# A change to a kernel

A Trainium2 kernel in raw Bass. Each change is traced through the code before it is run; then its result is given, and at the end why.

## The inputs

From the reference program:

~~~python
kernel_name = 'mk_adaln_d2_jaxref_r8_e86b7f'
~~~

The reference program's inputs, by name, type and shape:

~~~text
L0_attn_x: float32 [8, 1024, 128]
L0_attn_Wq: float32 [512, 128]
L0_attn_Wk: float32 [512, 128]
L0_attn_Wv: float32 [1024, 128]
L0_ffn_w_q: float32 [128, 2048]
L0_ffn_bn_gamma: float32 [2048]
L0_ffn_bn_beta: float32 [2048]
L0_ffn_keys: float32 [8, 32, 2, 128]
L0_ffn_down_embed: float32 [1024, 128]
L0_ffn_up_embed: float32 [1024, 128]
L0_c: float32 [8, 128]
L0_wmod: float32 [128, 768]
L1_attn_W_qkva: float32 [384, 128]
L1_attn_gamma: float32 [128]
L1_ffn_W_r: float32 [128, 128]
L1_ffn_W_k: float32 [128, 128]
L1_ffn_W_v: float32 [128, 128]
L1_ffn_mu_r: float32 [128]
L1_ffn_mu_k: float32 [128]
L1_c: float32 [8, 128]
L1_wmod: float32 [128, 768]
~~~

## The kernel

This version passes the check below. Parts that the changes do not touch are left out, as marked.

~~~python
from contextlib import ExitStack
import concourse.bass as bass
from concourse import mybir
P = 128
B, N, D = 8, 1024, 128
TB = N // P
TT = B * TB
H, R = 8, 64
G = 16
NK, TOPK = 32, 8
LAG, DEEP = 5, 8
ROW_STEPS = (4, 5, 6, 7, 8, 9, 11, 12)
OUT_0, OUT_1, WEIGHTS, MAXIMA = 2, 9, 13, 14
LOW_LAG = 2
LN_EPS, BN_EPS, NORM_EPS = 1e-5, 1e-5, 1e-12
HALF = N // 2
ROOT_D = float(D) ** 0.5
# ... lines 18 to 26 left out
def spread(ap, axis, count):
    ap = ap.unsqueeze(axis)
    shape = list(ap.shape)
    shape[axis] = count
    return ap.broadcast_to(shape)
class Chain:
    def __init__(self, eng, sem, base):
        self.eng, self.sem, self.base, self.n = eng, sem, base, 0
# ... lines 35 to 40 left out
    def after(self, n):
        self.eng.wait_ge(self.sem, self.base + n)
def build_attention(nc, x_dram, cT, wmod, w_qk, wv, xt, last_gate, ones, ident, ident_dram, half_neg, bank2, ring, obank, x_scratch, spare, wmod_sb, tile_sum, scales, table_loads):
    with ExitStack() as ctx:
        def sb(name, shape, dt=F32):
            return ctx.enter_context(nc.sbuf_tensor(name, shape, dt))
        def sem(name):
            return ctx.enter_context(nc.semaphore(name))
# ... lines 49 to 65 left out
        mean_var = sb("mean_var", [P, TB, 2])
# ... lines 67 to 136 left out
        turns = sem("turns")
# ... lines 138 to 227 left out
        def _(pool):
            for s in primed:
                nc.gpsimd.sem_inc(s, 1)
            pool.wait_ge(consts, 4)
            def turn_of(b):
                nc.gpsimd.sem_inc(turns, 1)
                nc.gpsimd.tensor_copy(turn_now[:], turns_m[:, b, :]).then_inc(turn_ready, 1)
            def values_of(b, i):
                nc.gpsimd.sem_inc(turns, 1)
                nc.gpsimd.tensor_copy(x1_h[:, i, :], x1_next[:, i, :]).then_inc(x1_h_ready, 1)
                pool.wait_ge(x1_h_ready, TB * b + i + 1)
                nc.gpsimd.tensor_tensor(x1_l[:, i, :], x1_next[:, i, :], x1_h[:, i, :].bitcast(F32), ALU.subtract).then_inc(x1_l_ready, 1)
# ... lines 240 to 246 left out
            def bias_terms():
                pool.wait_ge(table_loaded, 16 * len(table_loads))
                pool.wait_ge(w_ready, B * H + 1)
                nc.gpsimd.sem_inc(turns, 1)
                nc.gpsimd.tensor_tensor(bias_of, keysT, spread(scales[:, 1, :], 2, NK), ALU.mult).then_inc(bias_ready, 1)
            def second_k(g, h):
# ... lines 253 to 255 left out
                nc.gpsimd.sem_inc(turns, 1)
                nc.gpsimd.tensor_copy(k_h1[h % 2][0:R, :], k_hl[h % 2][0:R, :].bitcast(F32)).then_inc(k2_ready, 1)
            def low_part(g, s):
                i = s % DEEP
                pool.wait_ge(st_free[s % 4], 4 * g + s // 4 + 2)
                nc.gpsimd.sem_inc(turns, 1)
                nc.gpsimd.tensor_tensor(probs_l[:, i, :], probs[:, s % 4, :], probs_h[:, i, :].bitcast(F32), ALU.subtract).then_inc(low_ready, 1)
# ... lines 263 to 300 left out
        def _(act):
            def wait_full(b, at):
                act.wait_ge(ring_full[bank_of(at)], filled(at))
            def turned_h(b, ahead):
                for k in range(2):
                    at = located(b, "t", ahead, k)
                    wait_full(b, at)
                    for dst, ready in ((hT_h, hT_h_ready), (hT_f, hT_f_ready)):
                        nc.scalar.activation(dst[:, k * HALF:(k + 1) * HALF], ring[bank_of(at)][:], ACT.Identity,
                                             bias=first_cols[:, 0, b + ahead:b + ahead + 1], scale=first_cols[:, 1, b + ahead:b + ahead + 1]).then_inc(ready, 1)
            def q_and_k(b, h):
# ... lines 312 to 314 left out
                for k in range(2):
# ... lines 316 to 319 left out
                    nc.scalar.activation(q_hh[s][0:R, cols], bank[0:R, :], ACT.Copy).then_inc(hi_ready, 1)
                    nc.scalar.activation(k_hl[s][0:R, cols], bank[R:P, :], ACT.Copy).then_inc(hi_ready, 1)
                    nc.scalar.activation(q_hh[s][R:P, cols], bank[0:R, :], ACT.Copy).then_inc(hi_ready, 1)
            def output_weights(b, h):
# ... lines 324 to 327 left out
                nc.scalar.activation(w_out[h % 2][:, 0:D], ring[bank_of(at)][:, 0:D], ACT.Copy).then_inc(w_ready, 1)
            def sums_out(b, h, half):
# ... lines 330 to 333 left out
                nc.scalar.activation(sums[half][:], obank[half][:], ACT.Copy).then_inc(sum_read, 1)
            def negated_max(b, h):
                for k in range(2):
                    at = located(b, "r", h, k)
                    wait_full(b, at)
                    nc.scalar.activation(q_lm[h % 2][R:R + 1, k * HALF:(k + 1) * HALF], ring[bank_of(at)][0:1, :], ACT.Copy, scale=-1.0).then_inc(neg_ready, 1)
# ... lines 340 to 367 left out
            nc.scalar.activation(silu[:, 0], c_sb[:], ACT.Exp, scale=-1.0).then_inc(exp_done, 1)
# ... lines 369 to 379 left out
        def _(dve):
# ... lines 381 to 387 left out
            def moments_of(b, half):
                for t in range(4 * half, 4 * half + 4):
                    last = nc.vector.bn_stats(moments[:, t], xt[:, b * TB + t])
                return last
            def variance(link):
                for t in range(TB):
                    last = nc.vector.bn_aggr(mean_var[:, t], moments[:, t])
                link(last)
                nc.vector.tensor_scalar(var[:], mean_var[:, :, 1], LN_EPS, None, ALU.add).then_inc(var_ready, 1)
            def normed(b, half, dst):
                for t in range(4 * half, 4 * half + 4):
                    last = nc.vector.tensor_scalar(dst[:, t], xt[:, b * TB + t], mean_var[:, t, 0:1], rstd[:, t:t + 1], ALU.subtract, ALU.mult)
# ... lines 400 to 441 left out
            def last_moments(link, half):
# ... lines 443 to 446 left out
                for t in range(4 * half, 4 * half + 4):
                    last = nc.vector.bn_aggr(mean_var[:, t], moments[:, t])
                link(last)
                nc.vector.tensor_scalar(var[:, four], mean_var[:, four, 1], LN_EPS, None, ALU.add).then_inc(var_ready, 1)
# ... lines 451 to 489 left out
            def q_and_k(b, h):
# ... lines 491 to 493 left out
                for k in range(2):
# ... lines 495 to 497 left out
                    nc.vector.tensor_tensor(q_lm[s][0:R, cols], bank[0:R, :], q_hh[s][0:R, cols].bitcast(F32), ALU.subtract).then_inc(lo_ready, 1)
                    nc.vector.tensor_tensor(k_hl[s][R:P, cols], bank[R:P, :], k_hl[s][0:R, cols].bitcast(F32), ALU.subtract).then_inc(lo_ready, 1)
            def fine_h(b):
                for k in range(2):
# ... lines 502 to 504 left out
                    nc.vector.tensor_tensor(hT_l[:, cols], hT_f[:, cols], hT_h[:, cols].bitcast(F32), ALU.subtract).then_inc(hT_l_ready, 1)
# ... lines 506 to 582 left out
            nc.vector.tensor_tensor(w_qk_l[:], w_qk_sb[:], w_qk_h[:].bitcast(F32), ALU.subtract).then_inc(w_split, 1)
# ... lines 584 to 739 left out
def build_product_key_table(nc, a, h2, ones, half_neg, banks, bank2, w_eff, sim_bias, three_ones, neg_mean, tile_sum, spare, wmod_sb, scales,
# ... lines 741 to 743 left out
    with ExitStack() as ctx:
        def sb(name, shape, dt=F32):
            return ctx.enter_context(nc.sbuf_tensor(name, shape, dt))
        def sem(name):
            return ctx.enter_context(nc.semaphore(name))
# ... lines 749 to 774 left out
        bias, gram = bank2[0][:, 512:512 + G * NK], bank2[1][:, 0:D]
# ... lines 776 to 783 left out
        def _(act):
            nc.scalar.activation(bias_sb[:], bias[0:96], ACT.Copy).then_inc(bias_out, 1)
            nc.scalar.activation(sim_bias[:], bias[0:96], ACT.Copy).then_inc(bias_out, 1)
            act.wait_ge(sum_done, 2)
            nc.scalar.activation(neg_mean[:], banks[1][:, 0:1], ACT.Copy, scale=-1.0 / ntok).then_inc(mean_ready, 1)
            act.wait_ge(experts_loaded, 64)
            nc.scalar.activation(low_iota[:], count[:], ACT.Copy).then_inc(consts_made, 1)
            nc.scalar.activation(high_iota[:], count[:, 0:8], ACT.Copy).then_inc(consts_made, 1)
            for iota, ranks, at, first, n, step in ((early_iota, 7, 0, 1, 2, 1), (early_iota, 7, 2, 8, 2, 4), (late_iota, 5, 0, 3, 5, 1), (late_iota, 5, 5, 14, 1, 1),
                                                    (late_iota, 5, 6, 16, 4, 1), (late_iota, 5, 10, 9, 3, 1), (late_iota, 5, 13, 13, 2, 2)):
                nc.scalar.activation(iota[:, at:at + n, :], spread(count[:, first:first + (n - 1) * step + 1:step], 2, ranks * 2 * H), ACT.Copy).then_inc(consts_made, 1)
        @block.gpsimd
        def _(pool):
# ... lines 797 to 802 left out
            nc.gpsimd.tensor_tensor(bias_left[:, 0], bias_sb[:], sim_bias[:], ALU.subtract).then_inc(bias_parts, 1)
# ... lines 804 to 807 left out
            nc.gpsimd.tensor_tensor(bias_left[64:96, 1], bias_left[64:96, 0], sim_bias[64:96], ALU.subtract).then_inc(bias_parts, 1)
# ... lines 809 to 865 left out
PAIRS = TT // 2
STEPS_HOTS = 1
# ... lines 868 to 876 left out
def build_experts(nc, x2, x_scratch, hc, ident, ones, banks, wide, w_eff, sim_bias, three_ones, neg_mean, low_iota, high_iota, early_iota, late_iota, downT, up, hot_rule, gate0, half_neg, later_loads, lead):
    with ExitStack() as ctx:
        def sb(name, shape, dt=F32):
            return ctx.enter_context(nc.sbuf_tensor(name, shape, dt))
        def sem(name):
            return ctx.enter_context(nc.semaphore(name))
        low_hot = sb("low_hot", [P, P, P], F16)
        hcT = sb("hcT", [P, 2 * P])
        hT = sb("pk_hT", [P, 2 * P])
        act_g = sb("act_g", [P, 8, 2 * P])
        z = sb("z", [P, 8, 2, P])
        sims = sb("sims", [P, 2, 2, H, NK])
        top = sb("top", [P, 2, 2 * H, TOPK])
        top_i = sb("top_i", [P, 2, 2 * H, TOPK], U16)
        cand = sb("cand", [P, 2 * H, SLOTS])
        x_part = sb("x_part", [P, TOPK, 2 * H])
        y_part = sb("y_part", [P, TOPK, 2 * H])
        slot_ids = sb("slot_ids", [P, SLOTS - 1, 2 * H], F16)
        best = sb("best", [P, 2 * H, TOPK])
        best_i = sb("best_i", [P, TOPK, 2 * H], U16)
        early = sb("early_hot", [P, 4, 7, 2 * H], F16)
        late = sb("late_hot", [P, 15, 5, 2 * H], F16)
        chosen_u = sb("chosen_u", [P, 3, P], U32)
        to_turn = sb("to_turn", [P, 4, P], F16)
        shares = sb("shares", [P, P])
        ident_h = sb("ident_h", [P, P], F16)
        expd = sb("expd", [P, 2 * H, TOPK])
        tot = sb("tot", [P, 2, 2 * H])
        ids = sb("ids", [P, 2, P, 2], F16)
        parts = sb("parts", [P, 2, P, 2], F16)
        high_hot = sb("high_hot", [P, P, 8], F16)
        value_hot = sb("value_hot", [P, P, 2, 8], F16)
        low_less = sb("low_less", [P, P])
        codes = sb("codes", [CODES, PARTS, P], F16)
        c1, c1_dram, wmod1, wmod1_dram, mod_cols, shift_rows, scale_rows, spare_a, spare_b = lead
# ... lines 912 to 918 stand in the diff
        roots = sb("l1_roots", [P, 4])
        mod_in = sem("l1_mod_in")
# ... lines 921 to 928 stand in the diff
        h_ready = sem("l1_h4_ready")
        code_ready = sem("ex_code_ready")
        codes_made = sem("ex_codes_made")
        lows_full = sem("ex_lows_full")
        lows_read = sem("ex_lows_read")
        up_gated = sb("up_gated", [P, 8, D])
        gated_ready = sem("ex_gated")
        hc_stage = sb("hc_stage", [P, 2, D])
        stage_ready = sem("ex_stage")
        x_back = sem("ex_x_back")
        turns = sem("ex_turns")
        apart = sem("ex_apart")
        steps = sem("ex_steps")
        turned_h = sem("ex_turned_h")
        hcT_ready = sem("ex_hcT")
        hT_ready = sem("ex_hT")
        sims_full = sem("ex_sims_full")
        sims_read = sem("ex_sims_read")
        tops_ready = sem("ex_tops")
        found = sem("ex_found")
        id_parts = sem("ex_id_parts")
        cand_ready = sem("ex_cand")
        slots_ready = sem("ex_slots")
        less_max = sem("ex_less_max")
        best_ready = sem("ex_best")
        shares_ready = sem("ex_shares")
        coarse_share = sem("ex_coarse_share")
        ident_ready = sem("ex_ident")
        exp_done = sem("ex_exp")
# ... lines 958 to 969 left out
        out_read = sem("ex_out_read")
# ... lines 971 to 974 left out
        def _(sp):
            sp.dma_start(c1[:], c1_dram).then_inc(mod_in, 16)
            sp.dma_start(wmod1[:], wmod1_dram).then_inc(mod_in, 16)
            sp.dma_start(x2[:], x_scratch).then_inc(x_back, 16)
# ... lines 979 to 982 left out
        def _(act):
            def centred(u):
                act.wait_ge(turned_h, u + 1)
                nc.scalar.activation(hcT[:], h_bank[:, 0:2 * P], ACT.Identity, bias=neg_mean[:]).then_inc(hcT_ready, 1)
            def sims_out(u, q):
                act.wait_ge(sims_full, 2 * u + q + 1)
                nc.scalar.activation(sims[:, q].rearrange("p s h k -> p (s h k)"), sim_bank[q][:], ACT.Copy).then_inc(sims_read, 1)
            def front(u):
                centred(u)
                sims_out(u, 0)
                sims_out(u, 1)
            def uncentred(u):
                nc.scalar.activation(hT[:], h_bank[:, 0:2 * P], ACT.Copy).then_inc(hT_ready, 1)
            def float_ids(u):
                if not (isinstance(u, int) and u == 0):
                    act.wait_ge(slots_ready, 6 * u)
                act.wait_ge(found, u + 1)
                for dst, s, scale in ((x_part, 0, float(NK)), (y_part, 1, 1.0)):
                    nc.scalar.activation(dst[:], top_i[:, s].rearrange("p g k -> p k g"), ACT.Copy, scale=scale).then_inc(id_parts, 1)
# ... lines 1002 to 1004 left out
            def split_ids(u):
                act.wait_ge(split_ready, u + 1)
                if not (isinstance(u, int) and u == 0):
                    act.wait_ge(code_ready, 2 * PARTS * u)
                nc.scalar.activation(to_turn[:, 0:2, :], chosen_u[:, 1:3, :], ACT.Copy).then_inc(cast_done, 1)
                nc.scalar.activation(low_less[:], chosen_u[:, 1, :], ACT.Copy, bias=-127.0).then_inc(cast_done, 1)
            def coarse_shares(u):
                act.wait_ge(shares_ready, u + 1)
                nc.scalar.activation(to_turn[:, 2, :], shares[:], ACT.Copy, scale=W_SCALE).then_inc(coarse_share, 1)
            def turned_ids(u):
                act.wait_ge(turned, u + 1)
                nc.scalar.activation(ids[:, 0, 0:OWN], spread(turn_bank[:, 0:OWN], 2, 2), ACT.Copy).then_inc(ids_ready, 1)
                nc.scalar.activation(ids[:, 1], spread(turn_bank[:, 128:256], 2, 2), ACT.Copy).then_inc(ids_ready, 1)
                nc.scalar.activation(parts[:, 0], spread(turn_bank[:, 256:384], 2, 2), ACT.Copy).then_inc(parts_ready, 1)
                nc.scalar.activation(parts[:, 1], spread(turn_bank[:, 384:512], 2, 2), ACT.Copy).then_inc(parts_ready, 1)
            def activations(u, k):
                act.wait_ge(g_full, 2 * u + k + 1)
                nc.scalar.activation(act_g[:, 4 * k:4 * k + 4, :], wide[k][:].rearrange("p (e t) -> p e t", e=4),
                                     ACT.Gelu_apprx_tanh).then_inc(g_ready, 1)
            def lows(u, begin, end):
                for j in range(begin, end):
                    if j == 0 and not (isinstance(u, int) and u == 0):
                        act.wait_ge(w_full, 4 * u)
                    act.wait_ge(lows_full, BLOCKS * u + j + 1)
                    first = OWN + 4 * j
                    nc.scalar.activation(low_hot[:, first:first + 4, :], sim_bank[j % 2][:].rearrange("p (t m) -> p t m", t=4), ACT.Relu).then_inc(lows_read, 1)
            def middle(u, more):
                lows(u, 0, GELU_AT[0])
                activations(u, 0)
                lows(u, *GELU_AT)
                activations(u, 1)
                if more:
                    uncentred(u + 1)
                lows(u, GELU_AT[1], SUMS_AT)
            def back(u):
                act.wait_ge(out_full, u + 1)
                nc.scalar.activation(x2[:, bass.ds(2 * u, 2), :], turn_bank[:, 0:256].rearrange("p (q d) -> p q d", q=2), ACT.Copy).then_inc(out_read, 1)
            def modulation_rows():
                for n in range(2):
# ... lines 1044 to 1050 stand in the diff
                act.wait_ge(h_ready, u + 1)
# ... lines 1052 to 1089 stand in the diff
                sims_out(u + 2, 0)
                turned_ids(u + 1)
                sims_out(u + 2, 1)
                middle(u + 1, True)
                back(u)
                lows(u + 1, SUMS_AT, BLOCKS)
            nc.scalar.sem_inc(out_read, 1)
            front(0)
            uncentred(0)
            centred(1)
            act.wait_ge(mod_in, 32)
            nc.scalar.activation(silu[:, 0], c1[:], ACT.Exp, scale=-1.0).then_inc(silu_steps, 1)
            act.wait_ge(silu_steps, 4)
            nc.scalar.activation(silu_rows[:], spread(silu[:, 3], 2, P), ACT.Copy).then_inc(silu_steps, 1)
            float_ids(0)
            exponentials(0)
            modulation_rows()
            coarse_shares(0)
            split_ids(0)
            sims_out(1, 0)
            turned_ids(0)
            sims_out(1, 1)
            middle(0, True)
            lows(0, SUMS_AT, BLOCKS)
            for u in range(3):
                unit_of(u)
            with act.Fori(3, PAIRS - 2) as u:
                unit_of(u)
            float_ids(PAIRS - 1)
            exponentials(PAIRS - 1)
            unit_rows(PAIRS - 5)
            coarse_shares(PAIRS - 1)
            split_ids(PAIRS - 1)
            turned_ids(PAIRS - 1)
            middle(PAIRS - 1, False)
            back(PAIRS - 2)
            lows(PAIRS - 1, SUMS_AT, BLOCKS)
            back(PAIRS - 1)
        @block.vector
        def _(dve):
            def front(u, base):
                link = Chain(dve, steps, base)
                dve.wait_ge(sims_read, 2 * u + 2)
                nc.vector.sem_inc(apart, 1)
# ... lines 1134 to 1139 left out
                nc.vector.sem_inc(apart, 1)
# ... lines 1141 to 1146 left out
                nc.vector.sem_inc(apart, 1)
# ... lines 1148 to 1151 left out
                nc.vector.sem_inc(apart, 1)
# ... lines 1153 to 1164 left out
                nc.vector.sem_inc(apart, 1)
# ... lines 1166 to 1185 left out
                nc.vector.scalar_tensor_tensor(to_turn[:, 3, :], shares[:], W_SCALE, to_turn[:, 2, :], ALU.mult, ALU.subtract).then_inc(weights_ready, 1)
                return link.n
            def one_hots(u, base):
                link = Chain(dve, steps, base)
                dve.wait_ge(ids_ready, 2 * u + 1)
                nc.vector.tensor_tensor(low_hot[:, 0:OWN].rearrange("p t (m j) -> p t m j", j=2), spread(ids[:, 0, 0:OWN], 2, P // 2),
                                        spread(low_iota[:].rearrange("p (m j) -> p m j", j=2), 1, OWN), ALU.is_equal).then_inc(hots_ready, 1)
                dve.wait_ge(ids_ready, 2 * u + 2)
                nc.vector.tensor_tensor(high_hot[:].rearrange("p t (m j) -> p t m j", j=2), spread(ids[:, 1], 2, 4),
                                        spread(high_iota[:].rearrange("p (m j) -> p m j", j=2), 1, P), ALU.is_equal).then_inc(steps, 1)
                link.n += 1
                dve.wait_ge(parts_ready, 2 * u + 2)
                dve.wait_ge(steps, base + link.n)
                for part in range(2):
                    last = nc.vector.tensor_tensor(value_hot[:, :, part, :].rearrange("p t (m j) -> p t m j", j=2),
                                                   high_hot[:].rearrange("p t (m j) -> p t m j", j=2), spread(parts[:, part], 2, 4), ALU.mult)
                last.then_inc(hots_ready, 1)
                return link.n
            def weigh(u):
                dve.wait_ge(g_ready, 2 * u + 2)
                for k in range(2):
                    tok = slice(64 * k, 64 * k + 64)
                    dve.wait_ge(w_full, 4 * u + 2 * k + 2)
                    for q in range(2):
                        w = wide[q][:, 512 * k:512 * k + 512].rearrange("p (t e) -> p e t", e=8)
                        nc.vector.tensor_tensor(z[:, :, q, tok], w, act_g[:, :, q * P + 64 * k:q * P + 64 * k + 64], ALU.mult).then_inc(z_ready, 1)
            nc.vector.tensor_copy(ident_h[:], ident[:]).then_inc(ident_ready, 1)
            dve.wait_ge(silu_steps, 1)
            nc.vector.tensor_scalar(silu[:, 1], silu[:, 0], 1.0, None, ALU.add).then_inc(silu_steps, 1)
            dve.wait_ge(silu_steps, 2)
            nc.vector.reciprocal(silu[:, 2], silu[:, 1]).then_inc(silu_steps, 1)
            dve.wait_ge(silu_steps, 3)
# ... lines 1218 to 1229 stand in the diff
        def _(pe):
            def turn_h(u):
                if not (isinstance(u, int) and u == 0):
                    pe.wait_ge(hT_ready, u)
                for q in range(2):
                    src = hc[:, 2 * u + q, :] if isinstance(u, int) else hc_stage[:, q, :]
                    mm = nc.tensor.transpose(h_bank[:, q * P:(q + 1) * P], src, ident[:])
                mm.then_inc(turned_h, 1)
            def similarities(u, q):
                if q == 0:
                    pe.wait_ge(hcT_ready, u + 1)
                    if not (isinstance(u, int) and u == 0):
                        pe.wait_ge(sims_read, 2 * u)
                nc.tensor.matmul(sim_bank[q][:], hcT[:, q * P:(q + 1) * P], w_eff[:], start=True, stop=False)
                nc.tensor.matmul(sim_bank[q][:], three_ones[:], sim_bias[:], start=False, stop=True).then_inc(sims_full, 1)
            def low_square(u, j):
                if j < 2:
                    later = isinstance(u, int) and u == PAIRS - 1
                    pe.wait_ge(sims_read, 2 * u + (2 if later else 4))
                if j >= 2:
                    pe.wait_ge(lows_read, BLOCKS * u + j - 1)
                elif not (isinstance(u, int) and u == 0):
                    pe.wait_ge(lows_read, BLOCKS * u)
                part, at = j // (SHARE // 4), j % (SHARE // 4)
                if at == 0:
                    pe.wait_ge(code_ready, 2 * PARTS * u + 2 * part + 2)
                nc.tensor.matmul(sim_bank[j % 2][:], codes[:, part, :], hot_rule[0:CODES, 512 * at:512 * at + 512], start=True, stop=True).then_inc(lows_full, 1)
            def activations(u):
                pe.wait_ge(hT_ready, u + 1)
                if not (isinstance(u, int) and u == 0):
# ... lines 1260 to 1277 left out
            def turn(u):
                pe.wait_ge(weights_ready, u + 1)
                pe.wait_ge(cast_done, 2 * u + 1)
                if not (isinstance(u, int) and u == 0):
                    pe.wait_ge(out_read, u)
                if isinstance(u, int) and u == 0:
# ... lines 1284 to 1302 left out
            def combine(u):
                pe.wait_ge(z_ready, 4 * u + 4)
                if not (isinstance(u, int) and u == PAIRS - 1):
                    pe.wait_ge(parts_ready, 2 * u + 4)
                else:
                    pe.wait_ge(out_read, u + 1)
                pe.wait_ge(gated_ready, u + 1)
                more = not (isinstance(u, int) and u == PAIRS - 1)
                for q in range(2):
                    nc.tensor.matmul(turn_bank[:, q * D:(q + 1) * D], ident[:], x2[:, 2 * u + q, :], start=True, stop=False)
# ... lines 1313 to 1323 left out
            pe.wait_ge(mod_read, 5)
# ... lines 1325 to 1329 left out
            with pe.Fori(0, PAIRS - 2) as u:
# ... lines 1331 to 1338 left out
            expert_weights(PAIRS - 2)
            turn(PAIRS - 1)
            activations(PAIRS - 1)
            combine(PAIRS - 2)
            expert_weights(PAIRS - 1)
            combine(PAIRS - 1)
        @block.gpsimd
        def _(pool):
            def stage(u):
                pool.wait_ge(turned_h, u + 1)
                nc.gpsimd.sem_inc(turns, 1)
                nc.gpsimd.tensor_copy(hc_stage[:], hc[:, bass.ds(2 * u + 2, 2), :]).then_inc(stage_ready, 1)
                pool.wait_ge(stage_ready, u)
            def gate_up(b):
                gate = gate0[:, bass.ds(b, 1), :].rearrange("p o d -> p (o d)")
                nc.gpsimd.tensor_tensor(up_gated[:], up[:], spread(gate, 1, 8), ALU.mult).then_inc(gated_ready, 4)
                pool.wait_ge(gated_ready, 4 * b + 4)
            def candidates(u):
                x_top, y_top = top[:, 0], top[:, 1]
                pool.wait_ge(tops_ready, u + 1)
                nc.gpsimd.sem_inc(turns, 1)
                nc.gpsimd.tensor_tensor(cand[:, :, 0:8], spread(x_top[:, :, 0], 2, 8), y_top, ALU.add).then_inc(cand_ready, 1)
                nc.gpsimd.tensor_tensor(cand[:, :, 8:12], spread(x_top[:, :, 1], 2, 4), y_top[:, :, 0:4], ALU.add).then_inc(cand_ready, 1)
                nc.gpsimd.tensor_tensor(cand[:, :, 12:16].rearrange("p g (a b) -> p g a b", a=2), spread(x_top[:, :, 2:4], 3, 2), spread(y_top[:, :, 0:2], 2, 2), ALU.add).then_inc(cand_ready, 1)
                nc.gpsimd.tensor_tensor(cand[:, :, 16:20], x_top[:, :, 4:8], spread(y_top[:, :, 0], 2, 4), ALU.add).then_inc(cand_ready, 1)
            def less_best(u):
                pool.wait_ge(best_ready, u + 1)
                nc.gpsimd.sem_inc(turns, 1)
                nc.gpsimd.tensor_tensor(expd[:], best[:], spread(best[:, :, 0], 2, TOPK), ALU.subtract).then_inc(less_max, 1)
            def slots(u):
                pool.wait_ge(id_parts, 2 * u + 2)
                nc.gpsimd.sem_inc(turns, 1)
                for at, n, x, y in ((4, 5, spread(x_part[:, 0, :], 1, 5), y_part[:, 3:8, :]),
                                    (9, 5, x_part[:, 3:8, :], spread(y_part[:, 0, :], 1, 5)),
                                    (14, 3, spread(x_part[:, 1, :], 1, 3), y_part[:, 1:4, :]),
                                    (17, 2, x_part[:, 2:4, :], spread(y_part[:, 1, :], 1, 2)),
                                    (0, 2, spread(x_part[:, 0, :], 1, 2), y_part[:, 1:3, :]),
                                    (2, 2, x_part[:, 1:3, :], spread(y_part[:, 0, :], 1, 2))):
                    nc.gpsimd.tensor_tensor(slot_ids[:, at:at + n, :], x, y, ALU.add).then_inc(slots_ready, 1)
                pool.wait_ge(slots_ready, 6 * u + 6)
                nc.gpsimd.sem_inc(turns, 1)
            def rows_of_codes(u):
                pool.wait_ge(cast_done, 2 * u + 2)
                for part in range(PARTS):
                    if not (isinstance(u, int) and u == 0):
                        pool.wait_ge(lows_full, BLOCKS * u - BLOCKS + (part + 1) * (SHARE // 4))
                    nc.gpsimd.sem_inc(turns, 1)
                    some = slice(OWN + SHARE * part, OWN + SHARE * part + SHARE)
                    nc.gpsimd.tensor_tensor(codes[0:SHARE, part, :], to_turn[some, 0, :], low_less[some, :], ALU.mult).then_inc(code_ready, 1)
                    pool.wait_ge(code_ready, 2 * PARTS * u + 2 * part + 1)
                    nc.gpsimd.sem_inc(turns, 1)
# ... lines 1390 to 1398 stand in the diff
                nc.gpsimd.tensor_tensor(roots[:], floored[:], half_neg[:, 0:4], ALU.pow).then_inc(roots_ready, 1)
# ... lines 1400 to 1406 stand in the diff
                scale, shift = [spread(t[:, bass.ds(b, 1), :].rearrange("p o d -> p (o d)"), 1, 2) for t in (scale_rows, shift_rows)]
                pool.wait_ge(scaled_ready, 3 * u + 2)
                nc.gpsimd.sem_inc(turns, 1)
                nc.gpsimd.tensor_tensor(scratch[:, 6:8], scratch[:, 6:8], scale, ALU.mult).then_inc(scaled_ready, 1)
                pool.wait_ge(scaled_ready, 3 * u + 3)
                nc.gpsimd.sem_inc(turns, 1)
# ... lines 1413 to 1419 stand in the diff
            stage(1)
            candidates(0)
            less_best(0)
            slots(0)
            rows_of_codes(0)
            candidates(1)
            less_best(1)
            slots(1)
            stage(2)
            rows_of_codes(1)
            def batch_of_units(b):
                for i in range(4):
                    u = 4 * b + 1 + i
                    candidates(u + 1)
                    if i == 3:
                        pool.wait_ge(out_full, 4 * b + 4)
                        gate_up(b + 1)
                    if not (isinstance(b, int) and i == 0):
                        second_roots(u - 1)
                        modulated(u - 2, b - 1 if i == 0 else b)
                    less_best(u + 1)
                    slots(u + 1)
                    stage(u + 2)
                    rows_of_codes(u + 1)
            batch_of_units(0)
            with pool.Fori(1, B - 1) as b:
                batch_of_units(b)
            candidates(PAIRS - 2)
            second_roots(PAIRS - 4)
            modulated(PAIRS - 5, B - 2)
            less_best(PAIRS - 2)
            slots(PAIRS - 2)
            rows_of_codes(PAIRS - 2)
            candidates(PAIRS - 1)
            second_roots(PAIRS - 3)
            less_best(PAIRS - 1)
            slots(PAIRS - 1)
            rows_of_codes(PAIRS - 1)
def build_second_layer(nc, x2, units, w_qkva, w_rkv, cols, mod_cols, shift_rows, scale_rows, ident, half_neg, ring, obank, wide, out):
    with ExitStack() as ctx:
        def sb(name, shape, dt=F32):
            return ctx.enter_context(nc.sbuf_tensor(name, shape, dt))
        def sem(name):
            return ctx.enter_context(nc.semaphore(name))
# ... lines 1464 to 1469 left out
        mean_var = sb("l1_mean_var", [P, 2, TB, 2])
# ... lines 1471 to 1474 left out
        floored = sb("l1_floored", [P, TB])
# ... lines 1476 to 1525 left out
        def _(sp):
            for b in range(B):
                for k in range(2):
                    sp.wait_ge(x_ready, 2 * b + k + 1)
                    sp.dma_start(out[:, some(b, k), :], x2[:, some(b, k), :]).then_inc(stored, 16)
            sp.wait_ge(stored, 32 * B)
        @block.gpsimd
        def _(pool):
# ... lines 1534 to 1541 left out
            for b in range(-1, B):
# ... lines 1543 to 1548 left out
                if b == 1:
                    pool.wait_ge(last_steps, 7)
                    nc.gpsimd.tensor_tensor(r_norm[:], floored[:], half_neg[:, 0:TB], ALU.pow).then_inc(last_steps, 1)
        @block.scalar
        def _(act):
            def last_normed():
                act.wait_ge(last_steps, 3)
                for t in range(TB):
                    made = nc.scalar.activation(h[:, t], x2[:, (B - 1) * TB + t], ACT.Identity, bias=shift[:, t:t + 1], scale=rstd[:, 0, t:t + 1])
                made.then_inc(last_steps, 1)
            def last_squares():
                act.wait_ge(last_steps, 5)
                for t in range(TB):
                    made = nc.scalar.activation(units[:, (B - 1) * TB + t], h[:, t], ACT.Square, accum_out=squares[:, t:t + 1])
                made.then_inc(last_steps, 1)
            def last_units():
                act.wait_ge(last_steps, 8)
                for t in range(TB):
                    made = nc.scalar.activation(units[:, (B - 1) * TB + t], h[:, t], ACT.Copy, scale=r_norm[:, t:t + 1])
                made.then_inc(last_steps, 1)
            def turned_units(b, k):
                act.wait_ge(turned, 2 * b + k + 1)
                nc.scalar.activation(xnT[:, half(k)], ring[k][:], ACT.Copy, scale=gamma_s[:]).then_inc(xnT_ready, 1)
# ... lines 1572 to 1574 left out
            def shares(b, k, j):
                if j == of_k:
                    act.wait_ge(mix_turned, 2 * b + k + 1)
                nc.scalar.activation(mix_now[:, j, half(k)], obank[k][:], ACT.Identity,
                                     bias=now_cols[:, j, 0, b:b + 1], scale=now_cols[:, j, 1, b:b + 1]).then_inc(shares_ready, 1)
                nc.scalar.activation(mix_prev[:, j, 1 + k * HALF:1 + (k + 1) * HALF], obank[k][:], ACT.Identity,
                                     bias=prev_cols[:, j, 0, b:b + 1], scale=prev_cols[:, j, 1, b:b + 1]).then_inc(shares_ready, 1)
            def gates(b, k):
# ... lines 1583 to 1585 left out
                nc.scalar.activation(kact[:, half(k)], kact[:, half(k)], ACT.Square).then_inc(kact_ready, 1)
# ... lines 1587 to 1599 left out
                    act.wait_ge(consts_ready, 2)
                if back:
                    shares(b, 0, of_k)
                if scanning:
                    decays(b + 1, 1)
                if back:
                    shares(b, 0, of_r)
                    shares(b, 1, of_k)
                    shares(b, 1, of_r)
                if b == -1:
                    last_normed()
                if b == 1:
                    last_squares()
                if b == 2:
                    last_units()
        @block.vector
        def _(dve):
            link = Chain(dve, steps, 0)
            def moments_of(which, b, t0, t1):
                for t in range(t0, t1):
                    last = nc.vector.bn_stats(moments[:, which, t], x2[:, b * TB + t])
                return last
            def variance_of(which, ready):
                for t in range(TB):
                    last = nc.vector.bn_aggr(mean_var[:, which, t], moments[:, which, t])
                link(last)
                nc.vector.tensor_scalar(var[:, which], mean_var[:, which, :, 1], LN_EPS, None, ALU.add).then_inc(ready, 1)
            def last_shift():
                dve.wait_ge(last_steps, 2)
# ... lines 1629 to 1635 stand in the diff
                nc.vector.tensor_scalar(floored[:], squares[:], NORM_EPS * NORM_EPS, None, ALU.max).then_inc(last_steps, 1)
            def scan(b, k):
                dve.wait_ge(decay_ready, 2 * b + k + 1)
                dve.wait_ge(kv_full, 2 * b + k + 1)
                link(nc.vector.tensor_tensor_scan(scanned[:, half(k)], decay[:, half(k)], wide[1][:, half(k)], 0.0 if k == 0 else scanned[:, HALF - 1:HALF], ALU.mult, ALU.add))
            def gated_scan(b, k):
                dve.wait_ge(q_full, 2 * b + k + 1)
                nc.vector.scalar_tensor_tensor(y[:, half(k)], scanned[:, half(k)], gate(gate_a, b), wide[0][:, half(k)], ALU.mult, ALU.mult).then_inc(y_ready, 1)
            def add_scanned(b, k):
                dve.wait_ge(y_back, 2 * b + k + 1)
                nc.vector.tensor_tensor(x2[:, some(b, k)], x2[:, some(b, k)], ring[k][:].rearrange("p (t d) -> p t d", t=4), ALU.add).then_inc(x_scanned, 1)
            def second_moments(b, k):
                dve.wait_ge(x_scanned, 2 * b + k + 1)
                last = moments_of(1, b, 4 * k, 4 * k + 4)
                if k:
                    link(last)
            def mix_normed(b, k):
                if k == 0:
                    dve.wait_ge(rstd2_ready, b + 1)
                if b:
                    dve.wait_ge(mix_turned, 2 * b - 1 + k)
                for t in range(4 * k, 4 * k + 4):
                    made = nc.vector.tensor_scalar(mixed[:, t], x2[:, b * TB + t], mean_var[:, 1, t, 0:1], rstd[:, 1, t:t + 1], ALU.subtract, ALU.mult)
                made.then_inc(mixed_ready, 1)
            def gated(b, k):
                dve.wait_ge(v_full, 2 * b + k + 1)
                nc.vector.scalar_tensor_tensor(rgate[:, half(k)], rgate[:, half(k)], gate(gate_b, b), obank[k][:], ALU.mult, ALU.mult).then_inc(rv_ready, 1)
            def add_mixed(b, k):
                dve.wait_ge(rv_back, 2 * b + k + 1)
                nc.vector.tensor_tensor(x2[:, some(b, k)], x2[:, some(b, k)], obank[k][:].rearrange("p (t d) -> p t d", t=4), ALU.add).then_inc(x_ready, 1)
# ... lines 1666 to 1678 left out
            nc.vector.tensor_scalar(gamma_s[:], cols[:, 0:1], ROOT_D, None, ALU.mult).then_inc(consts_ready, 1)
# ... lines 1680 to 1801 left out
def build(nc, args, out):
    with ExitStack() as ctx:
        def sb(name, shape, dt=F32):
            return ctx.enter_context(nc.sbuf_tensor(name, shape, dt))
        bank2 = [ctx.enter_context(nc.psum_tensor(f"bank2_{i}", [P, N], F32)) for i in range(2)]
# ... lines 1807 to 1827 left out
        x2 = sb("x2", [P, TT, D])
# ... lines 1829 to 1834 left out
        shift_rows, scale_rows = spare[0], spare[1]
        later_loads = [(w_qkva, args["w_qkva"]), (w_rkv, args["w_rkv"]), (cols, args["cols"])]
        lead = (c1, args["c1"], wmod1, args["wmod1"], mod_cols, shift_rows, scale_rows, spare[2], spare[3])
        with ExitStack() as experts:
# ... lines 1839 to 1850 left out
            build_experts(nc, x2, out, xt, ident, ones, banks, bank2, w_eff, sim_bias, three_ones, neg_mean, low_iota, high_iota, early_iota, late_iota, downT, up, hot_rule,
                          gate0, half_neg, later_loads, lead)
        build_second_layer(nc, x2, xt, w_qkva, w_rkv, cols, mod_cols, shift_rows, scale_rows, ident, half_neg, ring, obank, bank2, out)
# ... lines 1854 to 1899 left out
~~~

## The check

Each version is built for the chip and then run in the instruction-level simulator with its race detector on. The run must end, and the outputs must be finite and agree with the reference within bounds. A version can fail by a data race, a semaphore race, a deadlock, NaN or inf, wrong values, a read of memory that it has not written, or a refusal by the build. The simulator fills memory that was never written with NaN and refuses most reads of bytes that still belong to an earlier tile.

## Change 1, to the kernel above

~~~diff
--- before.py
+++ after.py
@@ -912,7 +912,8 @@
         silu_rows = spare_a
         scratch = spare_b
         silu = sb("l1_silu", [P, 4, B])
-        neg_mu = sb("l1_neg_mu", [P, 2])
+        pair_stats = sb("l1_pair_stats", [P, 2, 6])
+        mean_var = sb("l1_pair_mean_var", [P, 2, 2])
         powers = sb("l1_powers", [P, 4])
         floors = sb("l1_floors", [P, 4])
         floored = sb("l1_floored4", [P, 4])
@@ -921,8 +922,9 @@
         silu_steps = sem("l1_silu_steps")
         mod_full = sem("l1_mod_full")
         mod_read = sem("l1_mod_read")
-        neg_mu_ready = sem("l1_neg_mu_ready")
-        powers_ready = sem("l1_powers_ready")
+        stats_ready = sem("l1_pair_stats_ready")
+        mean_var_ready = sem("l1_pair_mean_var_ready")
+        lengths_ready = sem("l1_lengths_ready")
         floored_ready = sem("l1_floored4_ready")
         roots_ready = sem("l1_roots_ready")
         scaled_ready = sem("l1_scaled_ready")
@@ -1044,7 +1046,7 @@
                     act.wait_ge(mod_full, n + 1)
                     both = wide[n][:].rearrange("p (b j d) -> p b j d", b=4, j=2)
                     nc.scalar.activation(shift_rows[:, 4 * n:4 * n + 4, :], both[:, :, 0, :], ACT.Copy).then_inc(mod_read, 1)
-                    nc.scalar.activation(scale_rows[:, 4 * n:4 * n + 4, :], both[:, :, 1, :], ACT.Copy, bias=ROOT_D, scale=ROOT_D).then_inc(mod_read, 1)
+                    nc.scalar.activation(scale_rows[:, 4 * n:4 * n + 4, :], both[:, :, 1, :], ACT.Copy, bias=1.0).then_inc(mod_read, 1)
                 act.wait_ge(mod_full, 3)
                 nc.scalar.activation(mod_cols[:].rearrange("p j b -> p (j b)"), turn_bank[:, 0:4 * B], ACT.Copy).then_inc(mod_read, 1)
             def length_sums(u):
@@ -1052,38 +1054,21 @@
                 nc.scalar.sem_inc(turns, 1)
                 for q in range(2):
                     row = hc[:, bass.ds(2 * u + q, 1), :].rearrange("p o d -> p (o d)")
-                    nc.scalar.activation(scratch[:, q], row, ACT.Square, accum_out=powers[:, 2 + q:3 + q])
-            def means(u):
-                act.wait_ge(out_read, u + 2)
-                nc.scalar.sem_inc(turns, 1)
-                for q in range(2):
-                    row = x2[:, bass.ds(2 * u + q, 1), :].rearrange("p o d -> p (o d)")
-                    last = nc.scalar.activation(scratch[:, 2 + q], row, ACT.Copy, scale=-1.0 / D, accum_out=neg_mu[:, q:q + 1])
-                last.then_inc(neg_mu_ready, 1)
+                    last = nc.scalar.activation(scratch[:, q], row, ACT.Square, accum_out=powers[:, 2 + q:3 + q])
+                last.then_inc(lengths_ready, 1)
             def unit_rows(u):
                 act.wait_ge(roots_ready, u + 2)
                 nc.scalar.sem_inc(turns, 1)
                 for q in range(2):
                     row = hc[:, bass.ds(2 * u + q, 1), :].rearrange("p o d -> p (o d)")
                     nc.scalar.activation(row, row, ACT.Copy, scale=roots[:, 2 + q:3 + q])
-            def square_sums(u):
-                act.wait_ge(neg_mu_ready, u + 1)
-                nc.scalar.sem_inc(turns, 1)
-                for q in range(2):
-                    row = x2[:, bass.ds(2 * u + q, 1), :].rearrange("p o d -> p (o d)")
-                    last = nc.scalar.activation(scratch[:, 4 + q], row, ACT.Square, bias=neg_mu[:, q:q + 1], accum_out=powers[:, q:q + 1])
-                last.then_inc(powers_ready, 1)
             def unit_of(u):
                 float_ids(u + 1)
                 exponentials(u + 1)
+                if not (isinstance(u, int) and u < 3):
+                    unit_rows(u - 3)
                 if not (isinstance(u, int) and u < 2):
                     length_sums(u - 2)
-                if not (isinstance(u, int) and u < 1):
-                    means(u - 1)
-                if not (isinstance(u, int) and u < 3):
-                    unit_rows(u - 3)
-                if not (isinstance(u, int) and u < 1):
-                    square_sums(u - 1)
                 centred(u + 2)
                 coarse_shares(u + 1)
                 split_ids(u + 1)
@@ -1218,12 +1203,38 @@
             nc.vector.tensor_tensor(silu[:, 3], silu[:, 2], c1[:], ALU.mult).then_inc(silu_steps, 1)
             n_front = front(0, 0)
             n_all = n_front + STEPS_HOTS
-            with dve.Fori(0, PAIRS - 1) as u:
+            def pair_moments(u):
+                dve.wait_ge(out_read, u + 2)
+                nc.vector.sem_inc(apart, 1)
+                if not (isinstance(u, int) and u == 0):
+                    dve.wait_ge(h_ready, u)
+                    nc.vector.sem_inc(apart, 1)
+                for q in range(2):
+                    row = x2[:, bass.ds(2 * u + q, 1), :].rearrange("p o d -> p (o d)")
+                    last = nc.vector.bn_stats(pair_stats[:, q], row)
+                last.then_inc(stats_ready, 1)
+            def pair_mean_var(u):
+                dve.wait_ge(stats_ready, u + 1)
+                nc.vector.sem_inc(apart, 1)
+                for q in range(2):
+                    last = nc.vector.bn_aggr(mean_var[:, q], pair_stats[:, q])
+                last.then_inc(mean_var_ready, 1)
+            def unit_of(u):
                 base = u * n_all + n_front
                 n = one_hots(u, base)
                 assert n == STEPS_HOTS, n
                 assert front(u + 1, base + n) == n_front
+                if not (isinstance(u, int) and u == 0):
+                    pair_moments(u - 1)
                 weigh(u)
+                if not (isinstance(u, int) and u == 0):
+                    pair_mean_var(u - 1)
+            unit_of(0)
+            with dve.Fori(1, PAIRS - 2) as u:
+                unit_of(u)
+            one_hots(PAIRS - 2, (PAIRS - 2) * n_all + n_front)
+            front(PAIRS - 1, (PAIRS - 2) * n_all + n_front + STEPS_HOTS)
+            weigh(PAIRS - 2)
             one_hots(PAIRS - 1, (PAIRS - 1) * n_all + n_front)
             weigh(PAIRS - 1)
         @block.tensor
@@ -1390,9 +1401,12 @@
                     nc.gpsimd.tensor_copy(codes[SHARE:2 * SHARE, part, :], to_turn[some, 0, :]).then_inc(code_ready, 1)
                     pool.wait_ge(code_ready, 2 * PARTS * u + 2 * part + 2)
             def second_roots(n):
-                pool.wait_ge(powers_ready, n)
+                if not (isinstance(n, int) and n == 1):
+                    pool.wait_ge(lengths_ready, n - 1)
+                    nc.gpsimd.sem_inc(turns, 1)
+                pool.wait_ge(mean_var_ready, n)
                 nc.gpsimd.sem_inc(turns, 1)
-                nc.gpsimd.tensor_tensor(floored[:, 0:2], powers[:, 0:2], floors[:, 0:2], ALU.add).then_inc(floored_ready, 1)
+                nc.gpsimd.tensor_tensor(floored[:, 0:2], mean_var[:, :, 1], floors[:, 0:2], ALU.add).then_inc(floored_ready, 1)
                 nc.gpsimd.tensor_scalar(floored[:, 2:4], powers[:, 2:4], NORM_EPS * NORM_EPS, None, ALU.max).then_inc(floored_ready, 1)
                 pool.wait_ge(floored_ready, 2 * n)
                 nc.gpsimd.sem_inc(turns, 1)
@@ -1400,7 +1414,7 @@
             def modulated(u, b):
                 pool.wait_ge(roots_ready, u + 1)
                 nc.gpsimd.sem_inc(turns, 1)
-                nc.gpsimd.tensor_tensor(scratch[:, 6:8], x2[:, bass.ds(2 * u, 2), :], spread(neg_mu[:], 2, D), ALU.add).then_inc(scaled_ready, 1)
+                nc.gpsimd.tensor_tensor(scratch[:, 6:8], x2[:, bass.ds(2 * u, 2), :], spread(mean_var[:, :, 0], 2, D), ALU.subtract).then_inc(scaled_ready, 1)
                 pool.wait_ge(scaled_ready, 3 * u + 1)
                 nc.gpsimd.sem_inc(turns, 1)
                 nc.gpsimd.tensor_tensor(scratch[:, 6:8], scratch[:, 6:8], spread(roots[:, 0:2], 2, D), ALU.mult).then_inc(scaled_ready, 1)
@@ -1413,7 +1427,7 @@
                 nc.gpsimd.tensor_tensor(hc[:, bass.ds(2 * u, 2), :], scratch[:, 6:8], shift, ALU.add).then_inc(h_ready, 1)
             nc.gpsimd.memset(codes[:], 1.0).then_inc(codes_made, 1)
             nc.gpsimd.memset(powers[:], 1.0).then_inc(codes_made, 1)
-            nc.gpsimd.memset(floors[:, 0:2], D * LN_EPS).then_inc(codes_made, 1)
+            nc.gpsimd.memset(floors[:, 0:2], LN_EPS).then_inc(codes_made, 1)
             nc.gpsimd.memset(floors[:, 2:4], NORM_EPS * NORM_EPS).then_inc(codes_made, 1)
             pool.wait_ge(codes_made, 4)
             gate_up(0)
@@ -1629,7 +1643,7 @@
                 nc.vector.scalar_tensor_tensor(shift[:], mean_var[:, 0, :, 0], -1.0, rstd[:, 0], ALU.mult, ALU.mult).then_inc(last_steps, 1)
             def last_modulated():
                 dve.wait_ge(last_steps, 4)
-                link(nc.vector.scalar_tensor_tensor(h[:], spread(scale_rows[:, B - 1], 1, TB), 1.0 / ROOT_D, h[:], ALU.mult, ALU.mult))
+                link(nc.vector.scalar_tensor_tensor(h[:], spread(scale_rows[:, B - 1], 1, TB), 1.0, h[:], ALU.mult, ALU.mult))
                 nc.vector.tensor_tensor(h[:], h[:], spread(shift_rows[:, B - 1], 1, TB), ALU.add).then_inc(last_steps, 1)
             def last_floor():
                 dve.wait_ge(last_steps, 6)
~~~

### Trace

1. Hunks in order.
- Allocations: `neg_mu` goes; `pair_stats` [P,2,6] and `mean_var` [P,2,2] arrive, in tensor sizes 56 bytes more per partition.
- Semaphores: two go; `stats_ready`, `mean_var_ready`, `lengths_ready` arrive.
- `scale_rows` becomes 1+s instead of ROOT_D·(1+s).
- ACT: `means` and `square_sums` go, `length_sums` now increments `lengths_ready`, and `unit_rows(u-3)` moves ahead of `length_sums(u-2)`.
- DVE: `pair_moments` and `pair_mean_var` are added; the loop is peeled to 0, Fori(1, 30), 30, 31.
- Pool: `second_roots` waits on `lengths_ready` and `mean_var_ready`; `floored` reads `mean_var[:, :, 1]`; `modulated` subtracts the mean.
- `floors[:, 0:2]` becomes LN_EPS; `last_modulated` uses 1.0.

2. Values. Previously `powers` held the sum of (x-mu)², that is D·var, with floor D·LN_EPS; the root was 1/(sqrt(D)·sqrt(var+eps)) and ROOT_D in `scale_rows` cancelled it. Now the root is (var+eps)^-0.5 and the scale is 1+s, the same product. `last_modulated` used 1/ROOT_D to undo the factor and now uses 1.0. The sign of the mean flips together with ADD becoming subtract. The other printed reader of `scale_rows` is `modulated`. The algebra agrees.

3. Shapes and operands. `bn_stats(pair_stats[:, q], row)` writes 6 values from a [P,128] row; `bn_aggr(mean_var[:, q], pair_stats[:, q])` writes mean and variance. `mean_var[:, :, 1]` is [P,2], like `floors[:, 0:2]`. `spread(mean_var[:, :, 0], 2, D)` is [P,2,128], like `scratch[:, 6:8]`. All are SBUF fp32, so Pool touches no PSUM. The tensor names are distinct from `l1_mean_var` and `l1_floored` in the second layer.

4. DVE peeling. The old loop covered u=0..30, then 31. The new one covers 0; 1..29; 30; 31. For 30, `one_hots` gets base 30·n_all+n_front and `front(31)` gets that plus STEPS_HOTS, equal to the loop's arithmetic; `weigh(30)` follows. The new functions do not increment `steps`, so the bases hold. Pair indices for moments: unit u handles u-1, hence pairs 0..28, giving `mean_var_ready` a final value of 29.

5. Does Pool ask for more than that? Unit u calls `second_roots(u-1)` and `modulated(u-2)`. Unit 2 calls n=1, needing `mean_var_ready` 1 (pair 0, DVE unit 1). Unit 28 calls n=27. The tail calls n=28 and n=29, needing 28 and 29. The last is pair 28, DVE unit 29. For `lengths_ready`, n=29 needs 28: ACT's Fori(3, 30) ends with u=29 and `length_sums(27)`, while `length_sums` began at unit 2 with pair 0, so 28 increments exist. The counts match exactly.

6. Could the new DVE wait form a cycle? In unit u `pair_moments(u-1)` waits `out_read` u+1. One increment is the initial `sem_inc`, and `back(0)` makes 2, so this is `back(u-1)` in ACT unit u-1. It needs `combine(u-1)`, which needs `z_ready` 4u, produced by `weigh(u-1)`, DVE's previous unit, plus `parts_ready` 2u+2 from `turned_ids(u)` in the same ACT unit, ahead of `back`. The printed PE tail puts `combine(30)` ahead of `expert_weights(31)`, so `combine(u-1)` does not need `weigh(u)`. ACT's `middle(u)` ahead of `back(u-1)` needs codes of u, from Pool unit u-1, whose `second_roots(u-2)` needs DVE unit u-2. No edge returns to DVE unit u.

7. The second wait there is `h_ready` u-1, meaning `modulated(u-2)` in Pool unit u. Pool gets there after `candidates(u+1)`, which needs `tops_ready` from DVE `front(u+1)`. That call precedes `pair_moments(u-1)` on DVE. Its `second_roots(u-1)` needs pair u-2's mean and variance, finished at the end of DVE unit u-1, and `lengths_ready` u-2, which is `length_sums(u-3)` in ACT unit u-1. `front(u+1)` may itself need `less_best(u+1)` through ACT's exponentials; that Pool call lies after `modulated(u-2)`, still independent of DVE's later part of unit u. Trips u=1 (`h_ready` 0), u=2 (1, Pool unit 2) and u=29 (28, Pool's tail `modulated(27)`) all resolve.

8. ACT's reorder: `unit_rows(u-3)` waits `roots_ready` u-1, from `second_roots(u-1)` in Pool unit u. That does not wait for `length_sums(u-2)`; it asks only u-2 lengths, through pair u-3. At u=3: `roots_ready` 2, n=2, needs `lengths_ready` 1, done at ACT unit 2. No cycle. The final `unit_rows(27)` waits 29, satisfied by n=29.

9. Is `roots[:, 2:4]` overwritten while `unit_rows(u-3)` reads it? `second_roots(u)` writes it after `lengths_ready` u-1, the increment of `length_sums(u-2)`, now behind `unit_rows(u-3)` on ACT. The Trainium skill's ScalarE queue is strict FIFO (PSUM page), and the increment is attached to the engine instruction. With the old order this would have been open; the swap closes it. The skipped wait for n=1 precedes every `unit_rows`.

10. `powers[:, 2:4]`: Pool reads it in `second_roots(u-1)`; ACT rewrites it in `length_sums(u-2)` after `h_ready` u-1, which `modulated(u-2)` increments after waiting for the roots. For n=1 and the memset, `pool.wait_ge(codes_made, 4)` gives 1.0, with no unwritten read; columns 0:2 are no longer read. The `accum_out` instruction carries `lengths_ready`, after the earlier q.

11. `mean_var` rewrite: `pair_mean_var(u)` follows, on DVE, the wait `h_ready` u, so `modulated(u-1)`, the last reader of pair u-1, is complete, as is the floor read before it. `pair_stats` rewrite: the same `h_ready` wait implies `mean_var_ready` u, hence the aggregate has read it. At pair 0 there is no earlier access. The read of `pair_stats` waits `stats_ready` u+1, covering the same-engine hazard the VectorE page warns about.

12. The removed `powers_ready` also ordered Pool after ACT's `modulation_rows`, needed by `shift_rows` and `scale_rows`. Now `modulated(0)` follows `mean_var_ready` 1, `stats_ready`, `out_read` 2, then `back(0)`, which ACT issues after `modulation_rows`. Pool's read of `x2` is covered by the same path. `scratch[:, 0:2]` stays ACT's and 6:8 stays Pool's.

13. Forecast: no data hazard, count mismatch or cycle is found in the printed lines. The riskiest new access is DVE's rewrite of `mean_var` against Pool's read, closed by `dve.wait_ge(h_ready, u)`; next is the `roots` rewrite, closed by the reorder plus `lengths_ready`. What remains are the unprinted bodies of `front` and PE's loop. A pass is expected.

Verdict before the run: it passes the check (chance of passing: 88 in 100).

### Result

The version passed the check.

## Why change 1 passed

A near version deadlocked:

~~~text
DeadlockException: Deadlock detected!
simulate(): machine quiescent with 6 timeline(s) still parked — deadlock:
  The program has branches, so an instruction said to be still to come may never run.
  Core 0: PL is stuck at I-31296 (EventSemaphore, just before kernel.py:1411): l1_pair_mean_var_ready (Sem181) is 28 and must be >= 29. Everything found on this core that adds to it has run; DVE I-28230 (BNStatsAggregate, kernel.py:1220) is the last in program order.
  Core 0: ACT is stuck at I-27643 (Activation, kernel.py:1006): ex_less_max (Sem207) is 31 and must be >= 32. PL I-31304 (TensorTensor, kernel.py:1380) would add 1, but comes 6 instructions after I-31296, where PL is stuck.
[cut]
~~~

From that version to this one:

~~~diff
--- before.py
+++ after.py
@@ -1231,11 +1231,9 @@
                     pair_mean_var(u - 1)
             unit_of(0)
-            with dve.Fori(1, PAIRS - 3) as u:
+            with dve.Fori(1, PAIRS - 2) as u:
                 unit_of(u)
-            for u in range(PAIRS - 3, PAIRS - 1):
-                base = u * n_all + n_front
-                one_hots(u, base)
-                front(u + 1, base + STEPS_HOTS)
-                weigh(u)
+            one_hots(PAIRS - 2, (PAIRS - 2) * n_all + n_front)
+            front(PAIRS - 1, (PAIRS - 2) * n_all + n_front + STEPS_HOTS)
+            weigh(PAIRS - 2)
             one_hots(PAIRS - 1, (PAIRS - 1) * n_all + n_front)
             weigh(PAIRS - 1)
@@ -1646,5 +1644,5 @@
             def last_modulated():
                 dve.wait_ge(last_steps, 4)
-                link(nc.vector.scalar_tensor_tensor(h[:], spread(scale_rows[:, B - 1], 1, TB), 1.0 / ROOT_D, h[:], ALU.mult, ALU.mult))
+                link(nc.vector.scalar_tensor_tensor(h[:], spread(scale_rows[:, B - 1], 1, TB), 1.0, h[:], ALU.mult, ALU.mult))
                 nc.vector.tensor_tensor(h[:], h[:], spread(shift_rows[:, B - 1], 1, TB), ALU.add).then_inc(last_steps, 1)
             def last_floor():
~~~

The easiest place to break is the trip count of a producer against its consumer's largest wait. Pool's tail calls `second_roots(PAIRS - 3)`, so `pool.wait_ge(mean_var_ready, n)` asks for 29. Only `pair_mean_var(u - 1)` increments that semaphore, and DVE calls it once for each loop trip after unit 0. With PAIRS = 32, `with dve.Fori(1, PAIRS - 2) as u:` runs u = 1 to 29, giving 29 increments for pairs 0 to 28. Units 30 and 31 are written out without moments and need none.

The near version looped over `dve.Fori(1, PAIRS - 3)`, u = 1 to 28. Its peeled units 29 and 30 called only `one_hots`, `front` and `weigh`. Pair 28 was never aggregated, and the message says so: `l1_pair_mean_var_ready` is 28 and must be >= 29, with everything found that adds to it already run. ACT's wait is a consequence: `ex_less_max` is 31 and needs 32 from `less_best(PAIRS - 1)`, which Pool issues after the wait where it is stuck.

The deciding rule comes from the code and the message: a wait is met only if the increments issued add up to at least its value. Reuse of `mean_var` is held by `dve.wait_ge(h_ready, u)`. No chip run is shown.

The trace in hindsight. The forecast was right. Step 5 decided it: DVE gives `mean_var_ready` 29 increments (u = 1 to 29), and `second_roots(29)` asks for 29. Recounted, `lengths_ready` gets 28 (ACT units 2 to 29) against a need of 28; the last `unit_rows(27)` waits for 29 roots; the sizes of the tensors grow by 48 + 16 - 8 = 56 bytes. Step 9 is false where it says that the old order would have left the `roots` rewrite open and that the swap closes it, and step 13 repeats this. `second_roots(u)` follows `candidates(u + 2)` on Pool, which waits for `tops_ready` from `front(u + 2)`. That waits for `sims_read` 2u + 6, the increment of `sims_out(u + 2, 1)`, which ACT issues after `unit_rows(u - 3)` in either order. The rewrite is safe, but the swap is not what makes it so. Steps 6 and 7 rest partly on left-out bodies of `front` and PE's loop; step 7 also omits Pool's `pool.wait_ge(out_full, 4 * b + 4)` before `second_roots`, which asks only for `combine(u - 1)` and closes no cycle. The pass settles those doubts for the simulator only; the chip is not run.

To carry over. When a software-pipelined loop is peeled and new work enters only some trips, count the increments over every peeled and looped trip, and compare the total with the largest wait in the consumer's tail.
